# A change to a kernel

A Trainium2 kernel in raw Bass. Each change is traced through the code before it is run; then its result is given, and at the end why.

## The inputs

From the reference program:

~~~python
kernel_name = 'mk_adaln_ffn_d1_seqx_r8_d6c93b'
~~~

The reference program's inputs, by name, type and shape:

~~~text
x: float32 [8, 128, 128]
itok_B_0_8: int32 [8]
L0_cond_W1: float32 [10, 128, 32]
L0_cond_b1: float32 [10, 32]
L0_cond_W2: float32 [10, 32, 128]
L0_cond_b2: float32 [10, 128]
L0_cond_gamma: float32 [10, 128]
L0_cond_beta: float32 [10, 128]
L0_ffn_router_w: float32 [8, 128]
L0_ffn_expert_gate: float32 [8, 128, 256]
L0_ffn_expert_up: float32 [8, 128, 256]
L0_ffn_expert_down: float32 [8, 256, 128]
L0_ffn_shared_gate: float32 [128, 256]
L0_ffn_shared_up: float32 [128, 256]
L0_ffn_shared_down: float32 [256, 128]
~~~

## The kernel

This version passes the check below. Parts that the changes do not touch are left out, as marked.

~~~python
from contextlib import ExitStack
import concourse.bass as bass
from concourse import mybir
from concourse.alu_op_type import AluOpType as ALU
P = 128
F32 = mybir.dt.float32
BF16 = mybir.dt.bfloat16
I32 = mybir.dt.int32
U32 = mybir.dt.uint32
ACT = mybir.ActivationFunctionType
AX_X = mybir.AxisListType.X
LN_EPS = 1e-5
def adaln_moe_kernel(nc, x, ids, w1, b1, w2, b2, gamma, beta, router_w,
                     expert_gate, expert_up, expert_down, shared_gate, shared_up, shared_down, out):
    B, S, H = x.shape
    L, _, A = w1.shape
    E, _, FF = expert_gate.shape
    K2 = FF // P
    T = B * S
    assert S == P and H == P and K2 == 2
    GROUPS = 2
    GB = B // GROUPS
    OVER = (T - P) // P
    TILES = E + OVER
    RARE = 4
    FIRST, KEPT, USED = 0, E, 2 * E
    AGAIN = 2 * E + 1
    ALL = AGAIN + E
    COUNT = ALL + 1
    ROW = H + 1
    SEGMENTS = [(0, 4), (4, B)]
    NO_TOKEN = 4 * T
    slots_x = nc.dram_tensor("slots_x", (TILES * P, ROW), F32, kind="Internal").ap()
    slots_r = nc.dram_tensor("slots_r", (TILES * P, H), F32, kind="Internal").ap()
    out_rows = out.rearrange("b s h -> (b s) h")
    with ExitStack() as ctx:
        def sb(name, shape, dt=F32):
            return ctx.enter_context(nc.sbuf_tensor(name, shape, dt))
        def sem(name):
            return ctx.enter_context(nc.semaphore(name))
        bank = [ctx.enter_context(nc.psum_tensor(f"bank{i}", [P, 512], F32)) for i in range(8)]
        ident = sb("ident", [P, P])
# ... lines 43 to 54 left out
        x_tok = sb("x_tok", [P, B, H])
        ids_sb = sb("ids_sb", [L, B], I32)
        w1_all = sb("w1_all", [P, L, A])
        w2_all = sb("w2_all", [A + 1, L, H])
        b1_rows = sb("b1_rows", [L, A])
        gamma_rows = sb("gamma_rows", [L, H])
        beta_rows = sb("beta_rows", [L, H])
        rw_rows = sb("rw_rows", [E, H])
        gu_sh = sb("gu_sh", [P, 2, FF])
        down_sh = sb("down_sh", [P, K2, H])
        gu_ex = sb("gu_ex", [P, E, 2 * FF])
        down_ex = sb("down_ex", [P, E, K2, H])
        lang_hot = sb("lang_hot", [L, B])
        params = sb("params", [P, 3 * B + E])
        w1_sel = sb("w1_sel", [P, B, A])
        xT = sb("xT", [P, B, S])
        hT = sb("hT", [A + 1, B, S])
        stats = sb("stats", [P, B, 6])
        mv = sb("mv", [P, B, 2])
# ... lines 74 to 82 left out
        ranked = sb("ranked", [P, B, E])
        first = sb("first", [P, B])
        hot = sb("hot", [P, B, E], BF16)
        over_k = sb("over_k", [E, OVER])
        over_n = sb("over_n", [E, GROUPS], BF16)
        base = sb("base", [P, B])
        place_hot = sb("place_hot", [P, B, E])
# ... lines 90 to 119 left out
        x_in = [sem(f"x_in{i}") for i in range(2)]
        ids_in, b1_in, w1_in, w2_in, par_in = sem("ids_in"), sem("b1_in"), sem("w1_in"), sem("w2_in"), sem("par_in")
        sh_in, gu_in, down_in = sem("sh_in"), sem("gu_in"), sem("down_in")
        pool_const, dve_const = sem("pool_const"), sem("dve_const")
        lang_hot_done, params_ps, params_done = sem("lang_hot_done"), sem("params_ps"), sem("params_done")
        w1_even, w1_odd, xT_ps, xT_done = sem("w1_even"), sem("w1_odd"), sem("xT_ps"), sem("xT_done")
        hT_ps, hT_act, hT_dve, v_ps = sem("hT_ps"), sem("hT_act"), sem("hT_dve"), sem("v_ps")
        stats_done, mv_done, std_done, rstd_done = sem("stats_done"), sem("mv_done"), sem("std_done"), sem("rstd_done")
        z_done, zT_ps = sem("z_done"), sem("zT_ps")
        nT_act, nT_dve = sem("nT_act"), sem("nT_dve")
        logits_ps, top_done, tanh_done, score_done = sem("logits_ps"), sem("top_done"), sem("tanh_done"), sem("score_done")
        route = [sem(f"route{g}") for g in range(GROUPS)]
        hot_done, pos_ps, pos_read, table_done = sem("hot_done"), sem("pos_ps"), sem("pos_read"), sem("table_done")
        count_ps, over_n_done, shift_ps, warm_set = sem("count_ps"), sem("over_n_done"), sem("shift_ps"), sem("warm_set")
        slot_done, over_ex_done = sem("slot_done"), sem("over_ex_done")
        n_ps, scaled = sem("n_ps"), sem("scaled")
# ... lines 136 to 138 left out
        PIECES = [(E, E + 1), (E + 1, E + RARE), (0, 3), (3, E), (E + RARE, TILES)]
# ... lines 140 to 142 left out
            def __init__(self, name, tiles, lag, copied):
                self.lag = lag
                self.copied = copied
                self.tiles = tiles
                self.n = len(tiles)
                self.over = sum(t >= E for t in tiles)
                self.exT_ps, self.exT_done = sem(f"{name}_exT_ps"), sem(f"{name}_exT_done")
                self.gu_ps, self.eg_done, self.eh_done = sem(f"{name}_gu_ps"), sem(f"{name}_eg_done"), sem(f"{name}_eh_done")
                self.ehT_ps, self.ehT_done = sem(f"{name}_ehT_ps"), sem(f"{name}_ehT_done")
                self.y_ps, self.y_copied = sem(f"{name}_y_ps"), sem(f"{name}_y_copied")
                self.y_done, self.y_out = sem(f"{name}_y_done"), sem(f"{name}_y_out")
        rare = Run("rare", list(range(E + RARE, TILES)), lag=2, copied=1)
        main = Run("main", list(range(E, E + RARE)) + list(range(E)), lag=4, copied=4)
        def rare_in_use(engine):
            engine.wait_ge(over_ex_done, 2)
            return engine.value_load(over_size[0:1, 0:1], min_val=0, max_val=P * OVER) > P * RARE
        def piece_of(j):
            return next(i for i, (a, b) in enumerate(PIECES) if a <= j < b)
        EX_X, EX_GU, EX_H, EX_Y = (2, 5), (0, 1), (4, 7), (3, 6)
        BY_ACT, BY_DVE = (0, 1, 2, 3, 4, 5, 6, 7), ()
        def z_place(b):
            bk, at = ((0, 0), (3, 0), (6, 0), (1, 0), (1, 1), (7, 0), (6, 1), (1, 2))[b]
            return bank[bk][:, at * S:(at + 1) * S]
        Z_LAST = tuple(range(B))
        NUM = (2, 5)
        SH_Y = (3, 6, 4, 5)
        SH_BANKS = [(0, 7), (1, 2)]
        def h_place(b):
            bk = bank[(2, 3, 6, 7)[2 * (b // GB) + b % 2]]
            at = (b % GB) // 2
            return bk[0:A, at * S:(at + 1) * S]
        RELU_ORDER = ((0, 1, 2, 3), (4, 6, 5, 7))
        def relu_done(b):
            return (hT_dve, b // 2 + 1) if b in (1, 3) else (hT_act, (0, 2, 4, 6, 5, 7).index(b) + 1)
        def load_numbers(engine, row, n, high):
            values = []
            for i in range(0, n, 4):
                regs = [engine.alloc_register(f"{row.name}_{k}") for k in range(i, min(i + 4, n))]
                engine.reg_load(regs, row[0:1, i:i + len(regs)])
                values += [engine.snap(r, min_val=0, max_val=high) for r in regs]
            return values
        block = ctx.enter_context(nc.Block())
        @block.sync
        def _(sp):
            xr = x.rearrange("b s h -> s b h")
            sp.dma_start(x_tok[:, 0:GB, :], xr[:, 0:GB, :]).then_inc(x_in[0], 16)
            sp.dma_start(ids_sb[:], ids.rearrange("(a b) -> a b", a=1).to_broadcast([L, B])).then_inc(ids_in, 16)
            sp.dma_start(x_tok[:, GB:B, :], xr[:, GB:B, :]).then_inc(x_in[1], 16)
            sp.dma_start(b1_rows[:], b1).then_inc(b1_in, 16)
            sp.dma_start(w2_all[0:A, :, :], w2.rearrange("l a h -> a l h")).then_inc(w2_in, 16)
            sp.dma_start(w2_all[A:A + 1, :, :], b2.rearrange("(a l) h -> a l h", a=1)).then_inc(w2_in, 16)
            sp.dma_start(gamma_rows[:], gamma).then_inc(par_in, 16)
            sp.dma_start(beta_rows[:], beta).then_inc(par_in, 16)
            sp.dma_start(rw_rows[:], router_w).then_inc(par_in, 16)
            sp.dma_start(gu_sh[:, 0, :], shared_gate).then_inc(sh_in, 16)
            sp.dma_start(gu_sh[:, 1, :], shared_up).then_inc(sh_in, 16)
            sp.dma_start(down_sh[:], shared_down.rearrange("(k p) h -> p k h", p=P)).then_inc(sh_in, 16)
            sp.wait_ge(dve_const, 3)
            sp.dma_start(slots_x.rearrange("(j p) w -> p j w", p=P),
                         empty_row[:].unsqueeze(1).to_broadcast([P, TILES, ROW])).then_inc(fill_x, 16)
# ... lines 203 to 216 left out
        def _(pool):
            nc.gpsimd.memset(ident[:], 0.0).then_inc(pool_const, 1)
            pool.wait_ge(pool_const, 1)
            nc.gpsimd.affine_select(out=ident[:], in_=ident[:], compare_op=ALU.not_equal, fill=1.0, base=0,
                                    pattern=[[-1, P]], channel_multiplier=1).then_inc(pool_const, 1)
            nc.gpsimd.iota(lang_no[:], [[0, 1]], base=0, channel_multiplier=1,
                           allow_small_or_imprecise_dtypes=True).then_inc(pool_const, 1)
            pool.wait_ge(ids_in, 16)
            lang = load_numbers(nc.gpsimd, ids_sb, B, L - 1)
            pool.wait_ge(w1_in, 16)
            for b in range(0, B, 2):
                nc.gpsimd.tensor_copy(w1_sel[:, b:b + 1, :], w1_all[:, bass.ds(lang[b], 1), :]).then_inc(w1_even, 1)
            nc.gpsimd.memset(tri[:], 1.0).then_inc(pool_const, 1)
            nc.gpsimd.memset(from_first[:, FIRST:E], float(P)).then_inc(pool_const, 1)
            nc.gpsimd.memset(from_first[:, KEPT:KEPT + E], 0.0).then_inc(pool_const, 1)
            nc.gpsimd.memset(from_first[:, USED:USED + 1], float(P)).then_inc(pool_const, 1)
            nc.gpsimd.memset(from_first[:, AGAIN:ALL], -float(P)).then_inc(pool_const, 1)
            nc.gpsimd.memset(from_all[:], float(P)).then_inc(pool_const, 1)
            pool.wait_ge(pool_const, 9)
            nc.gpsimd.affine_select(out=tri[:], in_=tri[:], compare_op=ALU.is_gt, fill=0.0, base=0,
                                    pattern=[[1, P]], channel_multiplier=-1).then_inc(pool_const, 1)
            nc.gpsimd.affine_select(out=from_first[:, FIRST:E], in_=from_first[:, FIRST:E], compare_op=ALU.is_gt,
                                    fill=0.0, base=0, pattern=[[1, E]], channel_multiplier=-1).then_inc(pool_const, 1)
            nc.gpsimd.affine_select(out=from_first[:, KEPT:KEPT + E], in_=from_first[:, KEPT:KEPT + E],
                                    compare_op=ALU.not_equal, fill=float(P), base=0, pattern=[[1, E]],
                                    channel_multiplier=-1).then_inc(pool_const, 1)
            nc.gpsimd.affine_select(out=from_first[:, AGAIN:ALL], in_=from_first[:, AGAIN:ALL], compare_op=ALU.is_gt,
                                    fill=float(P), base=0, pattern=[[1, E]], channel_multiplier=-1).then_inc(pool_const, 1)
            pool.wait_ge(pool_const, 13)
            nc.gpsimd.affine_select(out=from_first[:, AGAIN:ALL], in_=from_first[:, AGAIN:ALL],
                                    compare_op=ALU.not_equal, fill=0.0, base=0, pattern=[[1, E]],
                                    channel_multiplier=-1).then_inc(pool_const, 1)
            nc.gpsimd.affine_select(out=from_all[:], in_=from_all[:], compare_op=ALU.is_gt, fill=0.0, base=0,
                                    pattern=[[1, E + 1]], channel_multiplier=-1).then_inc(pool_const, 1)
            nc.gpsimd.iota(rev[:], [[-1, E]], base=E, channel_multiplier=0,
                           allow_small_or_imprecise_dtypes=True).then_inc(pool_const, 1)
            nc.gpsimd.iota(behind[:], [[-P, E]], base=P * (E - 1), channel_multiplier=0,
                           allow_small_or_imprecise_dtypes=True).then_inc(pool_const, 1)
            nc.gpsimd.iota(thresholds[:], [[P, OVER]], base=P, channel_multiplier=0,
                           allow_small_or_imprecise_dtypes=True).then_inc(pool_const, 1)
            nc.gpsimd.iota(bounds[:], [[P, OVER], [-P, E - 1]], base=P * (E - 2), channel_multiplier=0,
                           allow_small_or_imprecise_dtypes=True).then_inc(pool_const, 1)
            nc.gpsimd.iota(steps[:], [[P, OVER]], base=0, channel_multiplier=0,
                           allow_small_or_imprecise_dtypes=True).then_inc(pool_const, 1)
            nc.gpsimd.iota(x_rows[:, :, H].bitcast(I32), [[P, B]], base=0, channel_multiplier=1).then_inc(pool_const, 1)
            pool.wait_ge(pool_const, 21)
            pool.wait_ge(fill_x, 16)
            for b in range(B):
                pool.wait_ge(slot_done, b // GB + 1)
                pool.wait_ge(scaled, b + 1)
                nc.gpsimd.indirect_dma_start(
                    out=slots_x, out_offset=bass.IndirectOffsetOnAxis(ap=slot[:, b:b + 1], axis=0),
                    in_=x_rows[:, b, :], in_offset=None).then_inc(x_out, 16)
            pool.wait_ge(fill_r, 16)
            for b in range(B):
                pool.wait_ge(r_done, b + 1)
                nc.gpsimd.indirect_dma_start(
                    out=slots_r, out_offset=bass.IndirectOffsetOnAxis(ap=slot[:, b:b + 1], axis=0),
                    in_=r_rows[:, b, :], in_offset=None).then_inc(r_out, 16)
            def tiles_out(run):
                for i, tile in enumerate(run.tiles):
                    pool.wait_ge(slot_x_in[piece_of(tile)], 16)
                    pool.wait_ge(run.y_done, i + 1)
                    nc.gpsimd.indirect_dma_start(
                        out=out_rows,
                        out_offset=bass.IndirectOffsetOnAxis(ap=slot_x[:, tile, H:H + 1].bitcast(U32), axis=0),
                        in_=y[:, tile, :], in_offset=None, bounds_check=T - 1, oob_is_err=False,
                    ).then_inc(run.y_out, 16)
                pool.wait_ge(run.y_out, 16 * run.n)
            with nc.gpsimd.If(rare_in_use(nc.gpsimd)):
                tiles_out(rare)
            tiles_out(main)
            pool.wait_ge(slot_x_in[-1], 16)
            pool.wait_ge(slot_r_in[-1], 16)
        @block.tensor
        def _(pe):
            def keep_warm(n, blocks=4):
                for _ in range(n):
                    nc.tensor.matmul(bank[7][:, 0:blocks * P], warm[:], warm[:].unsqueeze(1).to_broadcast([P, blocks, P]),
                                     start=True, stop=True)
            def turn_z(b):
                pe.wait_ge(z_done, b + 1)
                last = nc.tensor.transpose(z_place(b), z[:, b, :], ident[:])
                if b in Z_LAST:
                    last.then_inc(zT_ps, 1)
            pe.wait_ge(warm_set, 1)
            keep_warm(8)
            pe.wait_ge(pool_const, 2)
            for g in range(GROUPS):
                pe.wait_ge(x_in[g], 16)
                for b in range(g * GB, (g + 1) * GB):
                    last = nc.tensor.transpose(bank[g][:, (b % GB) * S:(b % GB + 1) * S], x_tok[:, b, :], ident[:])
                last.then_inc(xT_ps, 1)
            lang = load_numbers(nc.tensor, ids_sb, B, L - 1)
            pe.wait_ge(b1_in, 16)
            pe.wait_ge(lang_hot_done, 1)
            pe.wait_ge(xT_done, 1)
            nc.tensor.matmul(bank[0][0:A, 2 * B:3 * B], b1_rows[:], lang_hot[:], start=True, stop=True
                             ).then_inc(params_ps, 1)
            for g in range(GROUPS):
                pe.wait_ge(xT_done, g + 1)
                for b in [*range(g * GB, (g + 1) * GB, 2), *range(g * GB + 1, (g + 1) * GB, 2)]:
                    pe.wait_ge(w1_odd if b % 2 else w1_even, b // 2 + 1)
                    last = nc.tensor.matmul(h_place(b), w1_sel[:, b, :], xT[:, b, :], start=True, stop=True)
                    if b % GB >= GB - 2:
                        last.then_inc(hT_ps, 1)
                for b in range(g * GB, (g + 1) * GB):
                    nc.tensor.matmul(bank[4 + g][:, (b % GB) * H:(b % GB + 1) * H], xT[:, b, :], ident[:],
                                     start=(b % GB == 0), stop=False, skip_group_check=True)
                pe.wait_ge(w2_in, 32)
                pe.wait_ge(dve_const, 1)
                for b in RELU_ORDER[g]:
                    pe.wait_ge(*relu_done(b))
                    last = nc.tensor.matmul(bank[4 + g][:, (b % GB) * H:(b % GB + 1) * H], hT[:, b, :],
                                            w2_all[:, bass.ds(lang[b], 1), :], start=False, stop=(b == RELU_ORDER[g][-1]),
                                            skip_group_check=True)
                    if g and b == RELU_ORDER[g][1]:
                        turn_z(0)
                    if g and b == RELU_ORDER[g][2]:
                        turn_z(1)
                last.then_inc(v_ps, 1)
                if g == 0:
                    pe.wait_ge(par_in, 48)
                    pe.wait_ge(xT_done, 2)
                    nc.tensor.matmul(bank[1][:, 0:B], gamma_rows[:], lang_hot[:], start=True, stop=True)
                    nc.tensor.matmul(bank[1][:, B:2 * B], beta_rows[:], lang_hot[:], start=True, stop=True)
                    nc.tensor.transpose(bank[1][:, 3 * B:3 * B + E], rw_rows[:], ident[0:E, 0:E]).then_inc(params_ps, 1)
            def router(first, end):
                for b in range(first, end):
                    if b in BY_DVE:
                        pe.wait_ge(nT_dve, BY_DVE.index(b) + 1)
                    else:
                        pe.wait_ge(nT_act, BY_ACT.index(b) + 1)
                    last = nc.tensor.matmul(bank[NUM[b // GB]][:, (b % GB) * E:(b % GB + 1) * E], nT[:, b, :],
                                            params[:, 3 * B:3 * B + E], start=True, stop=True)
                return last
            def shared_up(i, u, first=0, end=GB):
                (a, b), k = SEGMENTS[i // K2], i % K2
                if i >= 2:
                    pe.wait_ge(hs_done, i - 1)
                last = nc.tensor.matmul(bank[SH_BANKS[k][u]][:, first * S:end * S], gu_sh[:, u, k * P:(k + 1) * P],
                                        nT[:, a + first:a + end, :], start=True, stop=True)
                if end == GB:
                    last.then_inc(su_ps if u else sg_ps, 1)
            def shared_down(b):
                pe.wait_ge(hs_done, K2 * (b // GB + 1))
                pe.wait_ge(scaled, B)
                if b >= len(SH_Y):
                    pe.wait_ge(r_done, b - len(SH_Y) + 1)
                for k in range(K2):
                    last = nc.tensor.matmul(bank[SH_Y[b % len(SH_Y)]][:, 0:H], hs[:, k, b * S:(b + 1) * S],
                                            down_sh[:, k, :], start=(k == 0), stop=(k == K2 - 1))
                last.then_inc(sd_ps, 1)
            def turn_n(g):
                for b in range(g * GB, (g + 1) * GB):
                    last = nc.tensor.transpose(bank[3 + 3 * g][:, (b % GB) * H:(b % GB + 1) * H], nT[:, b, :], ident[:])
                last.then_inc(n_ps, 1)
            def count(g):
                pe.wait_ge(hot_done, g + 1)
                for b in range(g * GB, (g + 1) * GB):
                    last = nc.tensor.matmul(bank[4][0:E, COUNT:COUNT + 1], hot[:, b, :], ones[:, 0:1],
                                            start=False, stop=False, skip_group_check=True)
                last.then_inc(count_ps, 1)
            def places(g):
                at = bank[NUM[g]]
                nc.tensor.matmul(at[:, 0:GB * E], tri[:], hot[:, g * GB:(g + 1) * GB, :], start=True, stop=False,
                                 skip_group_check=True)
                for b in range((g + 1) * GB - 1):
                    after = max(b + 1, g * GB) - g * GB
                    last = nc.tensor.matmul(at[:, after * E:GB * E], ones[:],
                                            hot[:, b:b + 1, :].to_broadcast([P, GB - after, E]),
                                            start=False, stop=(b == (g + 1) * GB - 2), skip_group_check=True)
                last.then_inc(pos_ps, 1)
            turn_z(2)
            pe.wait_ge(params_done, 2)
            turn_z(3)
            keep_warm(1)
            router(0, GB).then_inc(logits_ps, 1)
            turn_n(0)
            pe.wait_ge(sh_in, 48)
            shared_up(0, 0, 0, 2)
            for b in (4, 5):
                turn_z(b)
            pe.wait_ge(pool_const, 21)
            pe.wait_ge(dve_const, 4)
            nc.tensor.matmul(bank[4][:, FIRST:FIRST + E], ones[0:1, :], behind[:], start=True, stop=False,
                             skip_group_check=True)
            count(0)
            places(0)
            pe.wait_ge(over_n_done, 1)
            nc.tensor.matmul(bank[4][:, 0:ALL], over_n[:, 0:1].to_broadcast([E, P]), from_first[:], start=False, stop=False,
                             skip_group_check=True).then_inc(shift_ps, 1)
            turn_z(6)
            shared_up(0, 0, 2, 4)
            pe.wait_ge(nT_act, 5)
            turn_z(7)
            router(4, B).then_inc(logits_ps, 1)
            shared_up(0, 1)
# ... lines 415 to 419 left out
            pe.wait_ge(over_n_done, 2)
            nc.tensor.matmul(bank[4][:, AGAIN:ALL + 1], over_n[:, 1:2].to_broadcast([E, P]), from_all[:], start=False,
                             stop=True, skip_group_check=True).then_inc(shift_ps, 1)
            shared_up(1, 1)
            for i in range(K2, K2 * len(SEGMENTS)):
                shared_up(i, 0)
                shared_up(i, 1)
            for b in range(1):
                shared_down(b)
            rare_used = rare_in_use(nc.tensor)
            expert = load_numbers(nc.tensor, over_ex, OVER, E - 1)
            for b in range(1, B):
                shared_down(b)
            def expert_tiles(run, expert):
                def turn_x(i):
                    pe.wait_ge(slot_x_in[piece_of(run.tiles[i])], 16)
                    if i >= 2:
                        pe.wait_ge(run.exT_done, i - 1)
                    nc.tensor.transpose(bank[EX_X[i % 2]][:, 0:P], slot_x[:, run.tiles[i], 0:H], ident[:]
                                        ).then_inc(run.exT_ps, 1)
                def gate_up(i):
# ... lines 441 to 443 left out
                    if i < run.over:
                        last = nc.tensor.matmul(bank[EX_GU[i % 2]][:], exT[:, i % 2, :],
                                                gu_ex[:, bass.ds(expert[i], 1), :], start=True, stop=True)
                    else:
                        for k in range(2 * K2):
                            last = nc.tensor.matmul(bank[EX_GU[i % 2]][:, k * P:(k + 1) * P],
                                                    gu_ex[:, expert[i], k * P:(k + 1) * P], exT[:, i % 2, :],
                                                    start=True, stop=True)
                    last.then_inc(run.gu_ps, 1)
                def turn_h(i):
                    pe.wait_ge(run.eh_done, i + 1)
                    if i >= 2:
                        pe.wait_ge(run.ehT_done, i - 1)
                    for k in range(K2):
                        last = nc.tensor.transpose(bank[EX_H[i % 2]][:, k * P:(k + 1) * P],
                                                   eh[:, i % 3, k * P:(k + 1) * P], ident[:])
                    last.then_inc(run.ehT_ps, 1)
                def down(i):
                    if i < run.over:
# ... lines 463 to 467 left out
                    for k in range(K2):
                        hidden = ehT[:, i % 2, k, :] if i < run.over else eh[:, i % 3, k * P:(k + 1) * P]
                        last = nc.tensor.matmul(bank[EX_Y[i % 2]][:, 0:H], hidden,
                                                down_ex[:, bass.ds(expert[i], 1), k, :],
                                                start=(k == 0), stop=(k == K2 - 1))
                    last.then_inc(run.y_ps, 1)
                turn_x(0)
                for i in range(run.n + 2):
                    if i + 1 < run.n:
                        turn_x(i + 1)
                    if i - 2 >= run.over:
                        down(i - 2)
                    if i < run.n:
                        gate_up(i)
                    if 0 <= i - 2 < run.over:
                        down(i - 2)
                    if 1 <= i <= run.over:
                        turn_h(i - 1)
            pe.wait_ge(r_done, B)
            pe.wait_ge(gu_in, 32)
            pe.wait_ge(down_in, 16)
            with nc.tensor.If(rare_used):
                expert_tiles(rare, expert[RARE:])
                pe.wait_ge(rare.y_done, rare.n)
            expert_tiles(main, expert[:RARE] + list(range(E)))
        @block.scalar
        def _(act):
            act.dma_start(w1_all[:], w1.rearrange("l h a -> h l a")).then_inc(w1_in, 16)
            act.wait_ge(warm_set, 2)
            nc.scalar.activation(std[:, 0:1], eps[:], ACT.Sqrt)
            for g in range(GROUPS):
                act.wait_ge(xT_ps, g + 1)
                nc.scalar.activation(xT[:, g * GB:(g + 1) * GB, :], bank[g][:], ACT.Copy).then_inc(xT_done, 1)
            act.wait_ge(params_done, 1)
            def relu(b):
                nc.scalar.activation(hT[0:A, b, :], h_place(b), ACT.Relu,
                                     bias=params[0:A, 2 * B + b:2 * B + b + 1]).then_inc(hT_act, 1)
            def deviation(g):
                act.wait_ge(mv_done, (g + 1) * GB)
                nc.scalar.activation(std[:, g * GB:(g + 1) * GB], mv[:, g * GB:(g + 1) * GB, 1], ACT.Sqrt, bias=eps[:]
                                     ).then_inc(std_done, 1)
            def affine(b):
                act.wait_ge(zT_ps, sum(c < b for c in Z_LAST) + 1)
                nc.scalar.activation(nT[:, b, :], z_place(b), ACT.Identity,
                                     scale=params[:, b:b + 1], bias=params[:, B + b:B + b + 1]).then_inc(nT_act, 1)
            def half_tanhs(g):
                act.wait_ge(top_done, g + 1)
                nc.scalar.activation(half_tanh[:, g * GB:(g + 1) * GB], top[:, g * GB:(g + 1) * GB], ACT.Tanh, scale=0.5
                                     ).then_inc(tanh_done, 1)
            def gate_silu(i):
                n = (SEGMENTS[i // K2][1] - SEGMENTS[i // K2][0]) * S
                act.wait_ge(sg_ps, i + 1)
                if i >= 2:
                    act.wait_ge(hs_done, i - 1)
                nc.scalar.activation(sg[:, i % 2, 0:n], bank[SH_BANKS[i % K2][0]][:, 0:n], ACT.Silu).then_inc(sg_done, 1)
            def scale_rows(b):
                act.wait_ge(n_ps, b // GB + 1)
                act.wait_ge(score_done, b // GB + 1)
                nc.scalar.activation(x_rows[:, b, 0:H], bank[3 + 3 * (b // GB)][:, (b % GB) * H:(b % GB + 1) * H],
                                     ACT.Copy, scale=score[:, b:b + 1]).then_inc(scaled, 1)
            act.wait_ge(hT_ps, 1)
            relu(0)
            relu(2)
            act.wait_ge(hT_ps, 3)
            relu(4)
            deviation(0)
            relu(6)
            act.wait_ge(hT_ps, 4)
            relu(5)
            relu(7)
            act.wait_ge(params_done, 2)
            affine(0)
            affine(1)
            affine(2)
            affine(3)
            deviation(1)
            act.wait_ge(std_done, GROUPS)
            nc.scalar.activation(half_tanh[:, B - 1:B], eps[:], ACT.Silu)
            half_tanhs(0)
            affine(4)
            affine(5)
            scale_rows(0)
            affine(6)
            scale_rows(1)
            affine(7)
            scale_rows(2)
            scale_rows(3)
# ... lines 555 to 560 left out
            def expert_tiles(run):
                def x_evacuate(i):
                    act.wait_ge(run.exT_ps, i + 1)
                    if i >= 2:
                        act.wait_ge(run.gu_ps, i - 1)
                    nc.scalar.activation(exT[:, i % 2, :], bank[EX_X[i % 2]][:, 0:P], ACT.Copy).then_inc(run.exT_done, 1)
                def h_evacuate(i):
                    act.wait_ge(run.ehT_ps, i + 1)
                    if i >= 2:
                        act.wait_ge(run.y_ps, i - 1)
                    nc.scalar.activation(ehT[:, i % 2, :, :], bank[EX_H[i % 2]][:, 0:FF], ACT.Copy).then_inc(run.ehT_done, 1)
                x_evacuate(0)
                for i in range(run.n + 1):
                    if i + 1 < run.n:
                        x_evacuate(i + 1)
                    if i < run.n:
                        act.wait_ge(run.gu_ps, i + 1)
                        if i >= 2:
                            act.wait_ge(run.eh_done, i - 1)
                        nc.scalar.activation(eg[:, i % 2, :], bank[EX_GU[i % 2]][:, 0:FF], ACT.Silu
                                             ).then_inc(run.eg_done, 1)
                    if 1 <= i <= run.over:
                        h_evacuate(i - 1)
            with nc.scalar.If(rare_in_use(nc.scalar)):
                expert_tiles(rare)
                act.wait_ge(rare.eh_done, rare.n)
            expert_tiles(main)
        @block.vector
        def _(dve):
            nc.vector.memset(warm[:], 0.0).then_inc(warm_set, 1)
            nc.vector.memset(eps[:], LN_EPS).then_inc(warm_set, 1)
            nc.vector.memset(hT[A:A + 1, :, :], 1.0).then_inc(dve_const, 1)
            nc.vector.memset(empty_row[:], 0.0).then_inc(dve_const, 1)
            dve.wait_ge(dve_const, 2)
            nc.vector.memset(empty_row[:, H:ROW].bitcast(I32), NO_TOKEN).then_inc(dve_const, 1)
            nc.vector.memset(ones[:], 1.0).then_inc(dve_const, 1)
            dve.wait_ge(ids_in, 16)
            dve.wait_ge(pool_const, 3)
            nc.vector.tensor_scalar(lang_hot[:], ids_sb[:], lang_no[0:L, :], None, ALU.is_equal).then_inc(lang_hot_done, 1)
            lang = load_numbers(nc.vector, ids_sb, B, L - 1)
            dve.wait_ge(w1_in, 16)
            for b in range(1, B, 2):
                nc.vector.tensor_copy(w1_sel[:, b:b + 1, :], w1_all[:, bass.ds(lang[b], 1), :]).then_inc(w1_odd, 1)
            dve.wait_ge(params_ps, 1)
            nc.vector.tensor_copy(params[0:A, 2 * B:3 * B], bank[0][0:A, 2 * B:3 * B]).then_inc(params_done, 1)
            dve.wait_ge(params_done, 1)
            def statistics(g):
                dve.wait_ge(v_ps, g + 1)
                for b in range(g * GB, (g + 1) * GB):
                    nc.vector.bn_stats(stats[:, b, :], bank[4 + g][:, (b % GB) * H:(b % GB + 1) * H]
                                       ).then_inc(stats_done, 1)
                for b in range(g * GB, (g + 1) * GB):
                    dve.wait_ge(stats_done, b + 1)
                    nc.vector.bn_aggr(mv[:, b, :], stats[:, b, :]).then_inc(mv_done, 1)
            def deviation(g):
                dve.wait_ge(std_done, g + 1)
                nc.vector.reciprocal(rstd[:, g * GB:(g + 1) * GB], std[:, g * GB:(g + 1) * GB]).then_inc(rstd_done, 1)
            def normalize(b):
                dve.wait_ge(rstd_done, b // GB + 1)
                nc.vector.tensor_scalar(z[:, b, :], bank[4 + b // GB][:, (b % GB) * H:(b % GB + 1) * H],
                                        mv[:, b, 0:1], rstd[:, b:b + 1], ALU.subtract, ALU.mult).then_inc(z_done, 1)
            def affine(b):
                dve.wait_ge(zT_ps, sum(c < b for c in Z_LAST) + 1)
                nc.vector.tensor_scalar(nT[:, b, :], z_place(b), params[:, b:b + 1], params[:, B + b:B + b + 1],
                                        ALU.mult, ALU.add).then_inc(nT_dve, 1)
            for b in range(1, GB, 2):
                dve.wait_ge(hT_ps, 2)
                nc.vector.tensor_scalar(hT[0:A, b, :], h_place(b), params[0:A, 2 * B + b:2 * B + b + 1], 0.0,
                                        ALU.add, ALU.max).then_inc(hT_dve, 1)
            statistics(0)
            dve.wait_ge(params_ps, 2)
            nc.vector.tensor_copy(params[:, 0:2 * B], bank[1][:, 0:2 * B])
            nc.vector.tensor_copy(params[:, 3 * B:3 * B + E], bank[1][:, 3 * B:3 * B + E]).then_inc(params_done, 1)
            deviation(0)
            for b in range(GB):
                normalize(b)
            statistics(1)
            def shared_hidden(i):
                (a, b), k = SEGMENTS[i // K2], i % K2
                dve.wait_ge(sg_done, i + 1)
                dve.wait_ge(su_ps, i + 1)
                nc.vector.tensor_tensor(hs[:, k, a * S:b * S], sg[:, i % 2, 0:(b - a) * S],
                                        bank[SH_BANKS[k][1]][:, 0:(b - a) * S], ALU.mult).then_inc(hs_done, 1)
            def residual(b):
                dve.wait_ge(sd_ps, b + 1)
                nc.vector.tensor_tensor(r_rows[:, b, :], bank[SH_Y[b % len(SH_Y)]][:, 0:H], x_tok[:, b, :], ALU.add
                                        ).then_inc(r_done, 1)
            def of(g, t):
                return t[:, g * GB:(g + 1) * GB]
            def numbers(g):
                return bank[NUM[g]][:, 0:GB * E].rearrange("p (b e) -> p b e", b=GB)
            def find_top(g):
                dve.wait_ge(logits_ps, g + 1)
                nc.vector.tensor_reduce(of(g, top), numbers(g), AX_X, ALU.max).then_inc(top_done, 1)
            def find_is_top(g):
                dve.wait_ge(top_done, g + 1)
                nc.vector.tensor_tensor(of(g, is_top), numbers(g), of(g, top).unsqueeze(2).to_broadcast([P, GB, E]),
                                        ALU.is_equal).then_inc(route[g], 1)
            def find_ranked(g):
                dve.wait_ge(route[g], 1)
                nc.vector.tensor_tensor(of(g, ranked), of(g, is_top), rev[:].unsqueeze(1).to_broadcast([P, GB, E]),
                                        ALU.mult).then_inc(route[g], 1)
            def find_first(g):
                dve.wait_ge(route[g], 2)
                nc.vector.tensor_reduce(of(g, first), of(g, ranked), AX_X, ALU.max).then_inc(route[g], 1)
            def find_hot(g):
                dve.wait_ge(route[g], 3)
                nc.vector.tensor_tensor(of(g, hot), of(g, ranked), of(g, first).unsqueeze(2).to_broadcast([P, GB, E]),
                                        ALU.is_equal).then_inc(hot_done, 1)
            def find_base(g):
                nc.vector.tensor_scalar(of(g, base), of(g, first), -float(P), float(P * E), ALU.mult, ALU.add
                                        ).then_inc(route[g], 1)
            def find_score(g):
                dve.wait_ge(tanh_done, g + 1)
                nc.vector.tensor_scalar(of(g, score), of(g, half_tanh), 0.5, 0.5, ALU.mult, ALU.add
                                        ).then_inc(score_done, 1)
            def find_over_n(g):
                dve.wait_ge(count_ps, g + 1)
                if g:
                    dve.wait_ge(over_n_done, g)
                nc.vector.tensor_scalar(over_k[:], thresholds[:], bank[4][0:E, COUNT:COUNT + 1], None, ALU.is_lt,
                                        ALU.add, accum_out=over_n[:, g:g + 1]).then_inc(over_n_done, 1)
            def find_place_hot(g):
                dve.wait_ge(pos_ps, g + 1)
                dve.wait_ge(hot_done, g + 1)
                nc.vector.tensor_tensor(of(g, place_hot), numbers(g), of(g, hot), ALU.mult).then_inc(pos_read, 1)
            def find_place(g):
                dve.wait_ge(pos_read, g + 1)
                nc.vector.tensor_reduce(of(g, place), of(g, place_hot), AX_X, ALU.add).then_inc(route[g], 1)
            def find_slot_fix(g):
                dve.wait_ge(route[g], 5)
                nc.vector.tensor_tensor(of(g, slot_fix), of(g, place), of(g, base), ALU.add).then_inc(route[g], 1)
            def find_shift_hot(g):
                dve.wait_ge(shift_ps, g + 1)
                at = AGAIN if g else FIRST
                nc.vector.tensor_tensor(of(g, shift_hot), of(g, hot),
                                        bank[4][:, at:at + E].unsqueeze(1).to_broadcast([P, GB, E]),
                                        ALU.mult).then_inc(route[g], 1)
            def find_shift(g, step):
                dve.wait_ge(route[g], step)
                nc.vector.tensor_reduce(of(g, shift), of(g, shift_hot), AX_X, ALU.add).then_inc(route[g], 1)
            def find_shifted(g, step, what):
                dve.wait_ge(route[g], step)
                nc.vector.scalar_tensor_tensor(out=of(g, shifted), in0=what, scalar=float(P), in1=of(g, shift),
                                               op0=ALU.is_ge, op1=ALU.mult).then_inc(route[g], 1)
            def find_slot(g, step, near):
                dve.wait_ge(route[g], step)
                nc.vector.tensor_tensor(of(g, slot), near, of(g, shifted), ALU.add).then_inc(slot_done, 1)
            dve.wait_ge(pool_const, 21)
            find_top(0)
            find_is_top(0)
            deviation(1)
            find_ranked(0)
            normalize(4)
# ... lines 715 to 786 left out
                def gated(i):
                    dve.wait_ge(run.eg_done, i + 1)
                    if i >= 3:
                        dve.wait_ge(run.ehT_ps if i - 3 < run.over else run.y_ps, i - 2)
                    nc.vector.tensor_tensor(eh[:, i % 3, :], eg[:, i % 2, :], bank[EX_GU[i % 2]][:, FF:2 * FF],
                                            ALU.mult).then_inc(run.eh_done, 1)
                def y_copy(i):
                    dve.wait_ge(run.y_ps, i + 1)
                    nc.vector.tensor_copy(y[:, run.tiles[i], :], bank[EX_Y[i % 2]][:, 0:H]).then_inc(run.y_copied, 1)
                def add_r(i):
                    tile = run.tiles[i]
                    dve.wait_ge(run.y_copied, i + 1)
                    dve.wait_ge(slot_r_in[piece_of(tile)], 16)
                    nc.vector.tensor_tensor(y[:, tile, :], y[:, tile, :], slot_r[:, tile, :], ALU.add
                                            ).then_inc(run.y_done, 1)
                def y_finish(i):
                    tile = run.tiles[i]
                    dve.wait_ge(run.y_ps, i + 1)
                    dve.wait_ge(slot_r_in[piece_of(tile)], 16)
                    nc.vector.tensor_tensor(y[:, tile, :], bank[EX_Y[i % 2]][:, 0:H], slot_r[:, tile, :], ALU.add
                                            ).then_inc(run.y_done, 1)
# ... lines 808 to 820 left out
_INS = ["x", "itok_B_0_8", "L0_cond_W1", "L0_cond_b1", "L0_cond_W2", "L0_cond_b2", "L0_cond_gamma", "L0_cond_beta",
        "L0_ffn_router_w", "L0_ffn_expert_gate", "L0_ffn_expert_up", "L0_ffn_expert_down",
        "L0_ffn_shared_gate", "L0_ffn_shared_up", "L0_ffn_shared_down"]
def kernel(**inputs):
# ... lines 825 to 827 left out
    from concourse.bass_utils import run_bass_kernel_spmd as _run
    nc = _bacc.Bacc("TRN2", target_bir_lowering=False, num_devices=1)
    arrays, args = {}, []
    for name in _INS:
        a = _np.ascontiguousarray(inputs[name])
        arrays[f"in_{name}_dram"] = a
        args.append(nc.dram_tensor(f"in_{name}_dram", a.shape, _mybir.dt.from_np(a.dtype), kind="ExternalInput").ap())
    out = nc.dram_tensor("out_dram", inputs["x"].shape, _mybir.dt.float32, kind="ExternalOutput").ap()
# ... lines 836 to 839 left out
~~~

## The check

Each version is built for the chip and then run in the instruction-level simulator with its race detector on. The run must end, and the outputs must be finite and agree with the reference within bounds. A version can fail by a data race, a semaphore race, a deadlock, NaN or inf, wrong values, a read of memory that it has not written, or a refusal by the build. The simulator fills memory that was never written with NaN and refuses most reads of bytes that still belong to an earlier tile.

## Change 1, to the kernel above

~~~diff
--- before.py
+++ after.py
@@ -299,48 +299,57 @@
                 last = nc.tensor.transpose(z_place(b), z[:, b, :], ident[:])
                 if b in Z_LAST:
                     last.then_inc(zT_ps, 1)
-            pe.wait_ge(warm_set, 1)
-            keep_warm(8)
-            pe.wait_ge(pool_const, 2)
-            for g in range(GROUPS):
+            def turn_tokens(g):
                 pe.wait_ge(x_in[g], 16)
                 for b in range(g * GB, (g + 1) * GB):
                     last = nc.tensor.transpose(bank[g][:, (b % GB) * S:(b % GB + 1) * S], x_tok[:, b, :], ident[:])
                 last.then_inc(xT_ps, 1)
-            lang = load_numbers(nc.tensor, ids_sb, B, L - 1)
-            pe.wait_ge(b1_in, 16)
-            pe.wait_ge(lang_hot_done, 1)
-            pe.wait_ge(xT_done, 1)
-            nc.tensor.matmul(bank[0][0:A, 2 * B:3 * B], b1_rows[:], lang_hot[:], start=True, stop=True
-                             ).then_inc(params_ps, 1)
-            for g in range(GROUPS):
+            def start_v(first, end):
+                nc.tensor.matmul(bank[4 + first // GB][:, (first % GB) * H:(first % GB + end - first) * H], ident[:],
+                                 x_tok[:, first:end, :], start=(first % GB == 0), stop=False, skip_group_check=True)
+            def adapter_down(g):
                 pe.wait_ge(xT_done, g + 1)
                 for b in [*range(g * GB, (g + 1) * GB, 2), *range(g * GB + 1, (g + 1) * GB, 2)]:
                     pe.wait_ge(w1_odd if b % 2 else w1_even, b // 2 + 1)
                     last = nc.tensor.matmul(h_place(b), w1_sel[:, b, :], xT[:, b, :], start=True, stop=True)
                     if b % GB >= GB - 2:
                         last.then_inc(hT_ps, 1)
-                for b in range(g * GB, (g + 1) * GB):
-                    nc.tensor.matmul(bank[4 + g][:, (b % GB) * H:(b % GB + 1) * H], xT[:, b, :], ident[:],
-                                     start=(b % GB == 0), stop=False, skip_group_check=True)
-                pe.wait_ge(w2_in, 32)
-                pe.wait_ge(dve_const, 1)
-                for b in RELU_ORDER[g]:
-                    pe.wait_ge(*relu_done(b))
-                    last = nc.tensor.matmul(bank[4 + g][:, (b % GB) * H:(b % GB + 1) * H], hT[:, b, :],
-                                            w2_all[:, bass.ds(lang[b], 1), :], start=False, stop=(b == RELU_ORDER[g][-1]),
-                                            skip_group_check=True)
-                    if g and b == RELU_ORDER[g][1]:
-                        turn_z(0)
-                    if g and b == RELU_ORDER[g][2]:
-                        turn_z(1)
-                last.then_inc(v_ps, 1)
-                if g == 0:
-                    pe.wait_ge(par_in, 48)
-                    pe.wait_ge(xT_done, 2)
-                    nc.tensor.matmul(bank[1][:, 0:B], gamma_rows[:], lang_hot[:], start=True, stop=True)
-                    nc.tensor.matmul(bank[1][:, B:2 * B], beta_rows[:], lang_hot[:], start=True, stop=True)
-                    nc.tensor.transpose(bank[1][:, 3 * B:3 * B + E], rw_rows[:], ident[0:E, 0:E]).then_inc(params_ps, 1)
+            def adapter_up(b):
+                pe.wait_ge(*relu_done(b))
+                last = nc.tensor.matmul(bank[4 + b // GB][:, (b % GB) * H:(b % GB + 1) * H], hT[:, b, :],
+                                        w2_all[:, bass.ds(lang[b], 1), :], start=False,
+                                        stop=(b == RELU_ORDER[b // GB][-1]), skip_group_check=True)
+                if b == RELU_ORDER[b // GB][-1]:
+                    last.then_inc(v_ps, 1)
+            pe.wait_ge(warm_set, 1)
+            keep_warm(7)
+            pe.wait_ge(pool_const, 2)
+            turn_tokens(0)
+            start_v(0, 1)
+            lang = load_numbers(nc.tensor, ids_sb, B, L - 1)
+            pe.wait_ge(b1_in, 16)
+            pe.wait_ge(lang_hot_done, 1)
+            nc.tensor.matmul(bank[6][0:A, 0:B], b1_rows[:], lang_hot[:], start=True, stop=True).then_inc(params_ps, 1)
+            adapter_down(0)
+            start_v(1, GB)
+            pe.wait_ge(w2_in, 32)
+            pe.wait_ge(dve_const, 1)
+            for b in RELU_ORDER[0]:
+                adapter_up(b)
+            pe.wait_ge(par_in, 48)
+            nc.tensor.matmul(bank[0][:, 0:B], gamma_rows[:], lang_hot[:], start=True, stop=True)
+            nc.tensor.matmul(bank[0][:, B:2 * B], beta_rows[:], lang_hot[:], start=True, stop=True)
+            nc.tensor.transpose(bank[0][:, 2 * B:2 * B + E], rw_rows[:], ident[0:E, 0:E]).then_inc(params_ps, 1)
+            turn_tokens(1)
+            start_v(GB, B)
+            adapter_down(1)
+            for b in RELU_ORDER[1][:2]:
+                adapter_up(b)
+            pe.wait_ge(params_done, 2)
+            turn_z(0)
+            adapter_up(RELU_ORDER[1][2])
+            turn_z(1)
+            adapter_up(RELU_ORDER[1][3])
             def router(first, end):
                 for b in range(first, end):
                     if b in BY_DVE:
@@ -388,7 +397,6 @@
                                             start=False, stop=(b == (g + 1) * GB - 2), skip_group_check=True)
                 last.then_inc(pos_ps, 1)
             turn_z(2)
-            pe.wait_ge(params_done, 2)
             turn_z(3)
             keep_warm(1)
             router(0, GB).then_inc(logits_ps, 1)
@@ -495,13 +503,12 @@
             act.dma_start(w1_all[:], w1.rearrange("l h a -> h l a")).then_inc(w1_in, 16)
             act.wait_ge(warm_set, 2)
             nc.scalar.activation(std[:, 0:1], eps[:], ACT.Sqrt)
-            for g in range(GROUPS):
+            def xT_evacuate(g):
                 act.wait_ge(xT_ps, g + 1)
                 nc.scalar.activation(xT[:, g * GB:(g + 1) * GB, :], bank[g][:], ACT.Copy).then_inc(xT_done, 1)
-            act.wait_ge(params_done, 1)
             def relu(b):
                 nc.scalar.activation(hT[0:A, b, :], h_place(b), ACT.Relu,
-                                     bias=params[0:A, 2 * B + b:2 * B + b + 1]).then_inc(hT_act, 1)
+                                     bias=params[0:A, b:b + 1]).then_inc(hT_act, 1)
             def deviation(g):
                 act.wait_ge(mv_done, (g + 1) * GB)
                 nc.scalar.activation(std[:, g * GB:(g + 1) * GB], mv[:, g * GB:(g + 1) * GB, 1], ACT.Sqrt, bias=eps[:]
@@ -509,7 +516,7 @@
             def affine(b):
                 act.wait_ge(zT_ps, sum(c < b for c in Z_LAST) + 1)
                 nc.scalar.activation(nT[:, b, :], z_place(b), ACT.Identity,
-                                     scale=params[:, b:b + 1], bias=params[:, B + b:B + b + 1]).then_inc(nT_act, 1)
+                                     scale=params[:, B + b:B + b + 1], bias=params[:, 2 * B + b:2 * B + b + 1]).then_inc(nT_act, 1)
             def half_tanhs(g):
                 act.wait_ge(top_done, g + 1)
                 nc.scalar.activation(half_tanh[:, g * GB:(g + 1) * GB], top[:, g * GB:(g + 1) * GB], ACT.Tanh, scale=0.5
@@ -525,12 +532,15 @@
                 act.wait_ge(score_done, b // GB + 1)
                 nc.scalar.activation(x_rows[:, b, 0:H], bank[3 + 3 * (b // GB)][:, (b % GB) * H:(b % GB + 1) * H],
                                      ACT.Copy, scale=score[:, b:b + 1]).then_inc(scaled, 1)
+            xT_evacuate(0)
+            act.wait_ge(params_done, 1)
             act.wait_ge(hT_ps, 1)
             relu(0)
             relu(2)
+            xT_evacuate(1)
+            deviation(0)
             act.wait_ge(hT_ps, 3)
             relu(4)
-            deviation(0)
             relu(6)
             act.wait_ge(hT_ps, 4)
             relu(5)
@@ -602,7 +612,7 @@
             for b in range(1, B, 2):
                 nc.vector.tensor_copy(w1_sel[:, b:b + 1, :], w1_all[:, bass.ds(lang[b], 1), :]).then_inc(w1_odd, 1)
             dve.wait_ge(params_ps, 1)
-            nc.vector.tensor_copy(params[0:A, 2 * B:3 * B], bank[0][0:A, 2 * B:3 * B]).then_inc(params_done, 1)
+            nc.vector.tensor_copy(params[0:A, 0:B], bank[6][0:A, 0:B]).then_inc(params_done, 1)
             dve.wait_ge(params_done, 1)
             def statistics(g):
                 dve.wait_ge(v_ps, g + 1)
@@ -625,12 +635,11 @@
                                         ALU.mult, ALU.add).then_inc(nT_dve, 1)
             for b in range(1, GB, 2):
                 dve.wait_ge(hT_ps, 2)
-                nc.vector.tensor_scalar(hT[0:A, b, :], h_place(b), params[0:A, 2 * B + b:2 * B + b + 1], 0.0,
+                nc.vector.tensor_scalar(hT[0:A, b, :], h_place(b), params[0:A, b:b + 1], 0.0,
                                         ALU.add, ALU.max).then_inc(hT_dve, 1)
             statistics(0)
             dve.wait_ge(params_ps, 2)
-            nc.vector.tensor_copy(params[:, 0:2 * B], bank[1][:, 0:2 * B])
-            nc.vector.tensor_copy(params[:, 3 * B:3 * B + E], bank[1][:, 3 * B:3 * B + E]).then_inc(params_done, 1)
+            nc.vector.tensor_copy(params[:, B:3 * B + E], bank[0][:, 0:2 * B + E]).then_inc(params_done, 1)
             deviation(0)
             for b in range(GB):
                 normalize(b)
~~~

### Trace

1. The diff, hunk by hunk.
   - PE front: helpers `turn_tokens`, `start_v`, `adapter_down` and `adapter_up` replace two loops. `keep_warm(8)` becomes 7. `start_v` forms x in banks 4 and 5 from `ident` and `x_tok`. The b1 product moves from bank 0 columns 2B:3B to bank 6 columns 0:B. Gamma, beta and router rows move from bank 1 to bank 0. `turn_tokens(1)` moves after group 0.
   - PE: `wait_ge(params_done, 2)` moves from before `turn_z(3)` to before `turn_z(0)`.
   - Act: `xT_evacuate` becomes a helper. Bias and scale columns of `params` shift. `xT_evacuate(1)` and `deviation(0)` come before `relu(4)`.
   - DVE: the b1 copy reads bank 6 into columns 0:B. ReLU bias columns shift. Two copies become one, into B:3B+E.

2. Layout of `params`, with B=8. b1 goes to columns 0..7, gamma to 8..15, beta to 16..23, router to 24..24+E-1. The copy `params[:, B:3 * B + E]` has width 16+E and its source `bank[0][:, 0:2 * B + E]` has the same width. Act's `affine` reads B+b and 2B+b, which are gamma and beta. The router still reads `3 * B:3 * B + E`. DVE's own `affine` keeps the old columns, but `BY_DVE = ()` and `BY_ACT` lists all eight, so no router wait depends on it; any call would lie in unprinted lines. The layout agrees.

3. Does `start_v` give the same x? Before, xT as stationary with `ident` moving gave x. Now `ident` stationary with `x_tok[:, first:end, :]` moving gives ident.T @ x_tok = x. Widths: (0,1) writes 128 columns, (1,4) writes columns 128:512 and (4,8) writes all 512 of bank 5, one bank at most each. Flags: (0,1) has start True and clears bank 4's bits on all four quadrants; (1,4) has start False and meets clear bits, so it overwrites. The up-projections then add where the bits are set, as the Trainium skill's PSUM page describes. (4,8) has start True. Its tokens are covered by the `x_in[g]` wait of the `turn_tokens` before it, and `ident` by `pool_const` 2. Values hold.

4. Bank 6. PE writes columns 0:8, and DVE reads them after `params_ps` 1. The next PE writer of bank 6 is `h_place(4)` in `adapter_down(1)`, behind `xT_done` 2. Act issues `xT_evacuate(1)` only after `act.wait_ge(params_done, 1)`, so that count implies the DVE read has ended. No collision.

5. Bank 0. Tokens of group 0 are read by `xT_evacuate(0)`. Gamma is written after `adapter_down(0)` has waited for `xT_done` 1. DVE reads bank 0 after `params_ps` 2. `turn_z(0)` writes bank 0 columns 0:128 behind `pe.wait_ge(params_done, 2)`. This moved wait closes the new overlap.

6. Banks 1, 3 and 7. `turn_tokens(1)` is the first writer of bank 1; `turn_z(3)` overwrites it after `xT_done` 2. `turn_z(1)` overwrites bank 3 after both `hT_dve` counts. Bank 7 is reused by `keep_warm(1)` after `hT_act` 6, reached through `adapter_up(7)`. Closed.

7. Can the new order lock up? Act does `relu(0)` and `relu(2)` (`hT_act` 2), then waits for `xT_ps` 2. PE reaches `turn_tokens(1)` after up-projections 0..3, which need `hT_act` 2 and `hT_dve` 2. DVE supplies the latter after `params_done` 1. `deviation(0)` needs `mv_done` 4, from `statistics(0)` after `v_ps` 1, given at b=3. Then `relu(4)` needs `hT_ps` 3, given at b=6, and `relu(5)` needs 4, given at b=7. PE's `params_done` 2 comes from DVE with no need of group 1. `turn_z(0)` needs `z_done` 1, hence `std_done` 1, which Act gives before `relu(4)`. `hT_act` order 0,2,4,6,5,7 still matches `relu_done`. No cycle.

8. Removed waits before `lang = load_numbers(nc.tensor, ids_sb, B, L - 1)`. `load_numbers` issues `engine.reg_load(regs, row[0:1, ...])`, a read of `ids_sb`. Pool and DVE each execute `wait_ge(ids_in, 16)` before it. Which PE wait covers the read? Before the change, PE had `warm_set` 1, `pool_const` 2, `x_in[0]` and `x_in[1]`. SP issues x group 0, then ids, then x group 1. The only one of those waits on anything issued after ids was `x_in[1]`, third on the same queue.

9. After the change PE passes `warm_set` 1, `pool_const` 2 and `x_in[0]`, then does four transposes and `start_v(0, 1)`, then the register load. `x_in[0]` belongs to the DMA issued before ids. `pool_const` 2 comes before Pool's `ids_in` wait. `warm_set` 1 is DVE's first memset. `lang_hot_done`, which would imply ids through DVE, is waited on two lines after the load. No chain from the ids DMA reaches this read.

10. Is it closed by queue order? The DMA page of the Trainium skill says completion is not FIFO per issuing engine, and an earlier DMA's semaphore says nothing about a later one in any case. The old form leaned on a later DMA of the same queue, which a checker ordering one queue's DMAs could accept; the new form lacks even that. In time, the small ids transfer probably lands during the transposes, so the values may well be right, with the ordering still missing. A detector that tracks register loads sees a DMA write and a PE read of `ids_sb` unordered. If ids landed late, unwritten bytes would be read, which is less likely.

11. Remaining places. Gamma, beta and router rows are behind `par_in` 48, b1 behind `b1_in`, w2 behind `w2_in` 32, and the ones row of `hT` behind `dve_const` 1. `w1_sel` waits are kept per b. The second `params` copy writes columns from 8 up while `relu(4..7)` reads 4..7, so they are disjoint. DVE reads bank 4 while PE writes bank 5.

12. Weighing. PSUM reuse, layout and wait counts all hold. The one fault found is that moving `turn_tokens(1)` also took `pe.wait_ge(x_in[1], 16)` from in front of the PE's register load of `ids_sb`. The forecast is a data race on `ids_sb`; the doubt is whether the detector counts register loads.

Verdict before the run: it fails with a data race (chance of passing: 27 in 100).

### Result

The version failed with a data race.

~~~text
RaceCondition: Single-core race (core 0)
READ(ids_sb) without proper synchronization with prior op WRITE(ids_sb) that updates ids_in to 16, but this READ only waited on ids_in >= 0. The prior op is SDMA packets on HWDGE queue of SP (qSPDynamicHW) engines 0,1,2,3,4,5,6,7,8,9 (#1 on engine 0).
Prior Instruction I-53 :  SP DMACopy out=[dt.int32@ids_sb_set:[[8, 10], [1, 8]]] in=[dt.int32@in_itok_B_0_8_dram_set:[[0, 10], [1, 8]]] queue=qSPDynamicHW mode=Copy oob_is_err=True cce_op=AluOpType.bypass single_packet=False ant_dge_precooked=True  update:S[ids_in]+=16
Current Instruction I-347 :  PE TensorLoad out=[R[PE_ids_sb_0], R[PE_ids_sb_1], R[PE_ids_sb_2], R[PE_ids_sb_3]] in=[dt.int32@ids_sb_set:[[8, 1], [1, 4]]] 
~~~

## Trying a fix

Steps 8 to 10 found this. I-347 is the PE's first `reg_load` of `ids_sb` in `load_numbers`; I-53 is SP's ids DMA, which adds 16 to `ids_in`. The PE's knowledge of `ids_in` is 0. The repair tried here supplies `wait_ge(ids_in, 16)` before that load, as Pool and DVE have.

~~~diff
--- before.py
+++ after.py
@@ -327,4 +327,5 @@
             turn_tokens(0)
             start_v(0, 1)
+            pe.wait_ge(ids_in, 16)
             lang = load_numbers(nc.tensor, ids_sb, B, L - 1)
             pe.wait_ge(b1_in, 16)
~~~

The full count of 16 on `ids_in` means that every part of the ids DMA has landed, so both PE register loads are ordered after it. SP issues that DMA without waiting on the PE, so no cycle arises, and no count changes. The PSUM reuse in banks 0, 1, 3, 6 and 7 was traced as closed. The remaining risk is a second fault that the race hid, in reordered PE work or in left-out lines. Chance of passing: 85 in 100.

The patched version passed the check.

The run confirms that with `pe.wait_ge(ids_in, 16)` in place the version passes the check, and no second fault shows; the patched version was not run on a chip. The patch cures the fault, since the PE load now follows the ids DMA's full count. It gives up no part of the change. PE meets that dependence anyway at `lang_hot_done`, before its next product. The wait need not be a new one, though: the load placed below `pe.wait_ge(lang_hot_done, 1)` would follow the ids DMA through DVE's own `ids_in` wait. That version was not run.

## Why change 1 failed

A reader must be ordered after the DMA that wrote its bytes has landed. The full count of that DMA's semaphore gives this order, whether the reader waits on it directly or through another engine, and so does any other wait that implies the landing. Before the change, `pe.wait_ge(x_in[1], 16)` protected the load. By the Trainium skill's DMA page, the 128-partition x transfer uses all 16 engines, and each engine's semaphore write lands after its earlier writes, so the full count covered ids.

A chip could be harmed too. Had ids landed late, the registers would hold stale values and `w2_all[:, bass.ds(lang[b], 1), :]` would use wrong weights. That is not run.

The trace in hindsight. The forecast was right, and by the real cause. Steps 8 and 9 decided it, and they hold: they list PE's remaining waits and find none that reaches the ids DMA. Step 10 left the old cover half weighed ("a checker ordering one queue's DMAs could accept"). With ids on engines 0 to 9 and the later x DMA on 16, the DMA page makes that cover sound on the chip. The result settles step 12's doubt: the detector does count register loads. Steps 2 to 7, on layout, bank reuse and wait counts, have support from the patched version, which passes in the simulator and keeps all those parts, though no run tested any of them alone. Step 2 touched left-out lines, for calls of DVE's `affine`, and it said so; step 10's remark that ids probably lands in time was a guess.

To carry over. When a block with a DMA wait moves past a register load or other read, list the waits the reader still has and check that one follows from the DMA that writes those bytes; a wait on a later DMA of the same queue may have been its only cover.
